# A change to a kernel

A Trainium2 kernel in raw Bass. Each change is traced through the code before it is run; then its result is given, and at the end why.

## The inputs

The reference program's inputs, by name, type and shape:

~~~text
L0_attn_x: float32 [4, 1024, 128]
L0_attn_w_down_q: float32 [64, 128]
L0_attn_w_down_kv: float32 [64, 128]
L0_attn_w_up_q: float32 [1024, 64]
L0_attn_w_up_k: float32 [1024, 64]
L0_attn_w_up_v: float32 [1024, 64]
L0_attn_w_out: float32 [128, 1024]
L0_attn_ln_scale: float32 [128]
L0_attn_ln_bias: float32 [128]
L0_ffn_router_kernel_DE: float32 [128, 8]
L0_ffn_kernel_gating_EDF: float32 [8, 128, 256]
L0_ffn_kernel_up_EDF: float32 [8, 128, 256]
L0_ffn_kernel_down_EFD: float32 [8, 256, 128]
~~~

## The kernel

This version passes the check below. Parts that the changes do not touch are left out, as marked.

~~~python
from contextlib import ExitStack
from itertools import count
import numpy as np
import concourse.bass as bass
from concourse import mybir
F32 = mybir.dt.float32
F32R = mybir.dt.float32r
F16 = mybir.dt.float16
BF16 = mybir.dt.bfloat16
U32 = mybir.dt.uint32
ALU = mybir.AluOpType
ACT = mybir.ActivationFunctionType
AX = mybir.AxisListType.X
P = 128
B, S, D = 4, 1024, 128
H, DH = 16, 64
E, F = 8, 256
LN_EPS = 1e-5
ROPE_BASE = 10000.0
SCALE = 1.0 / 8.0
TILES = S // P
HALF = 512
CHUNKS = S // HALF
PAIRS = H // 2
STEPS = 16
FT = F // P
VW = 130
VLO = VW - DH
WBLOCKS = 5
LAST = PAIRS * B - 1
EXPERT_UNITS = CHUNKS * E
TURNS = EXPERT_UNITS * FT
ROUTE_TURNS = (22, 24, 25, 26, 27, 28, 29, 30)
SPLIT_LAG = 2
DOWN_LAG = 4
HALF_TILES = HALF // P
ROUTE = 17
FEED = ([("proj", a, c, swap) for a in range(2) for c in range(CHUNKS) for swap in range(2)]
        + [("value", 0, c, 0) for c in range(CHUNKS)]
        + [("max", 0, t, c) for t in range(TILES) for c in range(CHUNKS)]
        + [("max", 1, t, c) for t in range(2) for c in range(CHUNKS)] + [("turn", 0, 0, 0)]
        + [("max", 1, t, c) for t in range(2, TILES) for c in range(CHUNKS)] + [("turn", 1, 0, 0)])
NFEED = len(FEED)
LAST_MAX = [("max", a, TILES - 1, CHUNKS - 1) for a in range(2)]
FEED_AT = {job: n for n, job in enumerate(FEED)}
ATTN = [("attn", 0, c, 0) for c in range(CHUNKS)]
OUT = [("out", 0, c, 0) for c in range(CHUNKS)]
FEED_IN = {0: FEED[0:3], 1: FEED[3:6], 2: FEED[6:8], 3: FEED[8:10], 4: FEED[10:12], 5: FEED[12:16], 6: FEED[16:18],
           7: FEED[18:22], 8: FEED[22:24], 9: FEED[24:27], 10: FEED[27:30], 11: FEED[30:33], 12: FEED[33:36],
           13: FEED[36:39], 14: FEED[39:43], 15: FEED[43:44]}
FINISH_IN = {6: ATTN, 8: OUT}
SCORE_BANKS, JOB_BANKS = 3, 3
KEY_TILES = 2 * STEPS
WEIGHTS_STEP, WOUT_STEP = 4, 12
POOL_STEPS = (4, 6, 7, 8, 10, 11, 12, 14)
DVE_STEPS = tuple(s for s in range(STEPS) if s not in POOL_STEPS)
LAG = 2
def jobs_in(step, feeds, finishes):
    return (FINISH_IN.get(step, []) if finishes else []) + (FEED_IN.get(step, []) if feeds else [])
IN_ORDER = [job for step in range(STEPS) for job in jobs_in(step, True, True)]
BANK_OF = {job: n % JOB_BANKS for n, job in enumerate(IN_ORDER)}
def low_parts_done(step):
    own = POOL_STEPS if step % STEPS in POOL_STEPS else DVE_STEPS
    return own is POOL_STEPS, len(own) * (step // STEPS) + own.index(step % STEPS) + 1
def program(nc, x, w_pairs, w_out, w_down, ln_scale, ln_bias, router, w_gate, w_up, w_dn,
            rope_cos, rope_sin, identity, expert_rows, expert_ids, out):
    with ExitStack() as ctx:
        def sb(name, shape, dt=F32, where=ctx):
            return where.enter_context(nc.sbuf_tensor(name, shape, dt))
        def sem(name):
            return ctx.enter_context(nc.semaphore(name))
        psum = ctx.enter_context(nc.psum_tensor("psum", [P, 8, HALF], F32))
        score_ps = [psum[:, i] for i in range(SCORE_BANKS)]
        bank = [psum[:, SCORE_BANKS + i] for i in range(JOB_BANKS)]
        outacc = psum[:, 6:8]
        latent_ps = [psum[:, 2 * i:2 * i + 2] for i in range(2)]
        turn_ps = psum[:, 4:6]
        gate_ps = [psum[:, i] for i in range(2)]
        up_ps = [psum[:, 2 + i] for i in range(2)]
        wrow_ps = psum[:, 4]
        down_ps = psum[:, 5]
        side_ps = [psum[:, 6 + i] for i in range(2)]
        def flat(t):
            return t.rearrange("p a n -> p (a n)")
        ident = sb("ident", [P, P])
        eps = sb("eps", [P, 1])
        spare = sb("spare", [P, 16])
        raw_two = sb("raw_two", [P, 2 * E * F])
        x_front = raw_two[:].rearrange("p (t d) -> p t d", d=D)
        oacc = sb("oacc", [D, B, S])
        moments_x = sb("moments_x", [P, B * TILES, 2])
        rstd_x = sb("rstd_x", [P, B * TILES])
        stats = sb("stats", [P, TILES, 6])
        moments = sb("moments", [P, TILES, 2])
        sdev = sb("sdev", [P, TILES])
        rstd = sb("rstd", [P, TILES])
        with ExitStack() as phase:
            def sb1(name, shape, dt=F32):
                return sb(name, shape, dt, phase)
            cos_sb = sb1("cos_sb", [P, S])
            sin_sb = sb1("sin_sb", [P, S])
            scale_sb = sb1("scale_sb", [P, 1])
            bias_sb = sb1("bias_sb", [P, 1])
            wd_sb = sb1("wd_sb", [D, 4 * DH])
            c_both = [[sb1(f"c_both{i}{b}", [P, S], F32R) for b in range(B)] for i in range(2)]
            w_raw = sb1("w_raw", [P, WBLOCKS, P])
            w_hi = sb1("w_hi", [P, WBLOCKS, P], F32R)
            w_lo = sb1("w_lo", [P, WBLOCKS, P], F32R)
            wo_raw = sb1("wo_raw", [P, D])
            wo_hi = sb1("wo_hi", [P, D], F32R)
            wo_lo = sb1("wo_lo", [P, D], F32R)
            vsl = [sb1(f"vsl{i}", [P, TILES, 2, VW], F16) for i in range(2)]
            t_sin = [sb1(f"t_sin{i}", [P, HALF]) for i in range(2)]
            rot = [sb1(f"rot{i}", [P, S]) for i in range(2)]
            qk_hi = [sb1(f"qk_hi{i}", [P, S], F32R) for i in range(2)]
            q_both = [[sb1(f"q_both{i}{h}", [P, S], F32R) for h in range(2)] for i in range(2)]
            k_twice = [[sb1(f"k_twice{i}{h}", [P, S], F32R) for h in range(2)] for i in range(2)]
            q_max = [sb1(f"q_max{h}", [DH + 2, S], F32R) for h in range(2)]
            k_ones = [sb1(f"k_ones{h}", [DH + 2, S], F32R) for h in range(2)]
            row_max = [sb1(f"row_max{h}", [P, CHUNKS, TILES]) for h in range(2)]
            max_all = [sb1(f"max_all{h}", [P, TILES]) for h in range(2)]
            max_parts = [sb1(f"max_parts{h}", [P, 2 * TILES], F32R) for h in range(2)]
            max_turned = [sb1(f"max_turned{h}", [2 * TILES, P], F32R) for h in range(2)]
            probs = [sb1(f"probs{i}", [P, 2, HALF]) for i in range(4)]
            probs_lo = [sb1(f"probs_lo{i}", [P, 2, HALF], F16) for i in range(4)]
            o_sb = [sb1(f"o_sb{i}", [P, 2, 2, VW]) for i in range(2)]
            o_sum = [sb1(f"o_sum{i}", [P, 4, DH]) for i in range(2)]
            o_rden = [sb1(f"o_rden{i}", [P, 4]) for i in range(2)]
            attn = sb1("attn", [P, TILES, P])
            aT_hi = sb1("aT_hi", [P, S], F32R)
            aT_lo = sb1("aT_lo", [P, S], F32R)
            n_front = probs[0][:].rearrange("p a (t d) -> p (a t) d", d=D)
            hT = rot[0]
            var_y = sb1("var_y", [P, TILES])
            rstd_y = sb1("rstd_y", [P, TILES])
            sdev_y = sb1("sdev_y", [P, TILES])
        router_sb = sb("router_sb", [D, E])
        ids_sb = sb("ids_sb", [P, TILES, E])
        rows_in = sb("rows_in", [2 * E, E * P])
        rows_r = sb("rows_r", [2 * E, E * P], F32R)
        x_all = sb("x_all", [P, B * TILES, D])
        raw_down = sb("raw_down", [P, E * FT * D])
        stage = [raw_two[:, 0:E * F], raw_two[:, E * F:2 * E * F], raw_down[:]]
        wg_hi = sb("wg_hi", [D, E * F], F32R)
        wg_lo = sb("wg_lo", [D, E * F], F32R)
        wu_hi = sb("wu_hi", [D, E * F], F32R)
        wu_lo = sb("wu_lo", [D, E * F], F32R)
        wn_hi = sb("wn_hi", [P, E * FT * D], F32R)
        wn_lo = sb("wn_lo", [P, E * FT * D], F32R)
        ln_st = [sb(f"ln_st{k}", [P, TILES, 6]) for k in range(3)]
        ln_mv = [sb(f"ln_mv{k}", [P, TILES, 2]) for k in range(3)]
        ln_dev = [sb(f"ln_dev{k}", [P, TILES]) for k in range(3)]
        ln_inv = [sb(f"ln_inv{k}", [P, TILES]) for k in range(3)]
        out_shift = sb("out_shift", [P, TILES])
        o_now = sb("o_now", [D, S])
        y_sb = sb("y_sb", [P, TILES, D])
        res_sb = sb("res_sb", [P, TILES, D])
        n1_sb = sb("n1_sb", [P, TILES, D])
        z_sb = sb("z_sb", [P, TILES, D])
        moe_sb = sb("moe_sb", [P, TILES, D])
        nf_sb = sb("nf_sb", [P, TILES, D])
        zT = sb("zT", [D, S])
        zT_hi = sb("zT_hi", [D, S], F32R)
        zT_lo = sb("zT_lo", [D, S], F32R)
        lg = sb("lg", [P, TILES, E])
        lmax = sb("lmax", [P, TILES])
        lexp = sb("lexp", [P, TILES, E])
        lsum = sb("lsum", [P, TILES])
        lrec = sb("lrec", [P, TILES])
        pr = sb("pr", [P, TILES, E])
        top = sb("top", [P, TILES, 8])
        top_at = sb("top_at", [P, TILES, 8], U32)
        top_f = sb("top_f", [P, TILES, 8])
        gap = sb("gap", [P, TILES])
        egap = sb("egap", [P, TILES])
        eden = sb("eden", [P, TILES])
        w_1 = sb("w_1", [P, TILES])
        w_2 = sb("w_2", [P, TILES])
        hot_1 = sb("hot_1", [P, TILES, E])
        hot_2 = sb("hot_2", [P, TILES, E])
        hot_w1 = sb("hot_w1", [P, TILES, E])
        hot_w2 = sb("hot_w2", [P, TILES, E])
        wfull = sb("wfull", [P, TILES, E])
        w_high = sb("w_high", [P, TILES, E], F32R)
        w_both = sb("w_both", [P, TILES, 2 * E])
        wT = sb("wT", [2 * E, S], F32R)
        act_sb = [sb(f"act_sb{i}", [P, HALF]) for i in range(2)]
        wrow_sb = [sb(f"wrow_sb{i}", [P, HALF]) for i in range(2)]
        actw_sb = [sb(f"actw_sb{i}", [P, HALF]) for i in range(2)]
        fuse = [sb(f"fuse{i}", [P, HALF]) for i in range(4)]
        f_hi = [sb(f"f_hi{i}", [P, HALF], F32R) for i in range(4)]
        f_lo = [sb(f"f_lo{i}", [P, HALF], F32R) for i in range(4)]
        dT = sb("dT", [D, HALF])
        consts_in, fills_done, x_in = sem("consts_in"), sem("fills_done"), sem("x_in")
        x_first, x_rest = sem("x_first"), sem("x_rest")
        ln_stats, ln_moments, ln_sdev, ln_rstd = sem("ln_stats"), sem("ln_moments"), sem("ln_sdev"), sem("ln_rstd")
        ln_steps, y_sdev, ln_y_inverse, n_ready = sem("ln_steps"), sem("y_sdev"), sem("ln_y_inverse"), sem("n_ready")
        n_turned, h_done = sem("n_turned"), sem("h_done")
        c_ready, c_hi_done, c_lo_done = sem("c_ready"), sem("c_hi_done"), sem("c_lo_done")
        raw_in, w_hi_done, w_done, v_hi_done = sem("raw_in"), sem("w_hi_done"), sem("w_done"), sem("v_hi_done")
        wo_in, wo_hi_done, wo_done = sem("wo_in"), sem("wo_hi_done"), sem("wo_done")
        aux_ready, aux_taken = sem("aux_ready"), sem("aux_taken")
        out_ready, out_taken, aT_hi_done = sem("out_ready"), sem("out_taken"), sem("aT_hi_done")
        rope_sum, qk_hi_done, qk_lo_done = sem("rope_sum"), sem("qk_hi_done"), sem("qk_lo_done")
        both_in = [sem("both_in0"), sem("both_in1")]
        score_in = [sem("score_in0"), sem("score_in1")]
        max_whole = sem("max_whole")
        max_hi, max_split = sem("max_hi"), sem("max_split")
        rows_put = [sem("rows_put0"), sem("rows_put1")]
        scores_ready, probs_done = sem("scores_ready"), sem("probs_done")
        lo_dve, lo_pool = sem("lo_dve"), sem("lo_pool")
        pv_done, o_copied, o_recip, o_added, o_done = (
            sem("pv_done"), sem("o_copied"), sem("o_recip"), sem("o_added"), sem("o_done"))
        o_moved, o_turned, y_done, res_done, x1_done = (
            sem("o_moved"), sem("o_turned"), sem("y_done"), sem("res_done"), sem("x1_done"))
        econsts_in, rows_done = sem("econsts_in"), sem("rows_done")
        stage_in = [sem(f"stage_in{i}") for i in range(3)]
        stage_hi, stage_lo = sem("stage_hi"), sem("stage_lo")
        st_done, mv_done, dev_done, inv_done = (
            [sem(f"{name}{k}") for k in range(3)] for name in ("st_done", "mv_done", "dev_done", "inv_done"))
        n1_done, z_done, nf_done = sem("n1_done"), sem("z_done"), sem("nf_done")
        z_turned, z_copied, z_hi_done, z_lo_done = sem("z_turned"), sem("z_copied"), sem("z_hi_done"), sem("z_lo_done")
        logits_ready, route_dve, route_act = sem("logits_ready"), sem("route_dve"), sem("route_act")
        w_turned, wT_done = sem("w_turned"), sem("wT_done")
        gate_ready, wrow_ready, up_ready, down_done = (
            sem("gate_ready"), sem("wrow_ready"), sem("up_ready"), sem("down_done"))
        act_done, wrow_done, actw_done = sem("act_done"), sem("wrow_done"), sem("actw_done")
        fuse_done, f_hi_done, f_lo_done = sem("fuse_done"), sem("f_hi_done"), sem("f_lo_done")
        dT_done, d_turned, d_taken, result_done, stored = (
            sem("dT_done"), sem("d_turned"), sem("d_taken"), sem("result_done"), sem("stored"))
        experts = [(w_gate, wg_hi, wg_lo), (w_up, wu_hi, wu_lo), (w_dn, wn_hi, wn_lo)]
        first_consts = ((ident, identity), (cos_sb, rope_cos), (sin_sb, rope_sin), (scale_sb, ln_scale),
                        (bias_sb, ln_bias), (wd_sb, w_down))
        expert_consts = ((router_sb, router), (ids_sb, expert_ids), (rows_in, expert_rows))
        block = ctx.enter_context(nc.Block())
        def batch_of(t, b):
            return t[:, bass.ds(b * TILES, TILES), :]
        def in_dram(t, b):
            return t[bass.ds(b, 1)].rearrange("b (t p) d -> p (b t) d", p=P)
        @block.sync
        def _(sp):
            for dst, src in first_consts:
                sp.dma_start(dst[:], src).then_inc(consts_in, 16)
            for b in range(B):
                sp.dma_start(batch_of(x_front, b), in_dram(x, b)).then_inc(x_in, 16)
            def load_weights(pair):
                sp.dma_start(w_raw[:], w_pairs[bass.ds(pair, 1)].rearrange("a p c n -> p (a c) n")).then_inc(raw_in, 16)
                sp.dma_start(wo_raw[:], w_out[bass.ds(pair, 1)].rearrange("a p n -> (a p) n")).then_inc(wo_in, 16)
            load_weights(0)
            def put(dst, src, h, signal):
                sp.dma_start(dst.bitcast(F32), src[h * DH:(h + 1) * DH, :].bitcast(F32)).then_inc(signal, 16)
            def feed(n, par, first):
                sp.wait_ge(qk_hi_done, 2 * n + 2)
                for h in range(2):
                    put(q_both[par][h][0:DH, :], qk_hi[0], h, both_in[h])
                    put(k_twice[par][h][0:DH, :], qk_hi[1], h, both_in[h])
                    put(k_twice[par][h][DH:P, :], qk_hi[1], h, both_in[h])
                    if h == 0:
                        sp.wait_ge(qk_lo_done, 2 * n + 1)
                    put(q_both[par][h][DH:P, :], rot[0], h, both_in[h])
                sp.wait_ge(qk_lo_done, 2 * n + 2)
                for h in range(2):
                    if not first:
                        sp.wait_ge(scores_ready, n * KEY_TILES - (KEY_TILES // 2) * (1 - h))
                    put(q_max[h][0:DH, :], qk_hi[0], h, score_in[h])
                    put(k_ones[h][0:DH, :], rot[1], h, score_in[h])
                    sp.wait_ge(aux_taken, n * NFEED + (FEED_AT[("turn", h, 0, 0)] + 1))
                    for part in range(2):
                        sp.dma_start(q_max[h][DH + part:DH + part + 1, :].bitcast(F32),
                                     max_turned[h][part * TILES:(part + 1) * TILES, :].bitcast(F32)).then_inc(rows_put[h], 16)
            feed(0, 0, True)
            feed(1, 1, False)
            sp.wait_ge(n_ready, B)
            for n in range(2):
                sp.dma_start(stage[n], experts[n][0]).then_inc(stage_in[n], 16)
            with sp.Fori(0, PAIRS - 1) as pair:
                sp.wait_ge(w_done, pair + 1)
                sp.wait_ge(wo_done, pair + 1)
                load_weights(pair + 1)
                for k in range(2, B + 2):
                    feed(pair * B + k, k % 2, False)
            for n in range(PAIRS * B - B + 2, PAIRS * B):
                feed(n, n % 2, False)
            sp.wait_ge(out_taken, 4 * PAIRS * B)
            sp.dma_start(batch_of(x_all, 0), in_dram(x, 0)).then_inc(x_first, 16)
            for dst, src in expert_consts:
                sp.dma_start(dst[:], src).then_inc(econsts_in, 16)
            sp.dma_start(stage[2], experts[2][0]).then_inc(stage_in[2], 16)
            for b in range(1, B):
                sp.dma_start(batch_of(x_all, b), in_dram(x, b)).then_inc(x_rest, 16)
            with sp.Fori(0, B) as b:
                sp.wait_ge(result_done, b + 1)
                sp.dma_start(in_dram(out, b), batch_of(x_all, b)).then_inc(stored, 16)
            sp.wait_ge(stored, 16 * B)
        @block.tensor
        def _(pe):
            def free(n, m, before):
                if before in ATTN:
                    pe.wait_ge(out_taken, 4 * m + (ATTN.index(before) + 1))
                elif before in OUT:
                    pe.wait_ge(out_taken, 4 * m + (OUT.index(before) + 3))
                elif before is not None:
                    pe.wait_ge(aux_taken, n * NFEED + (FEED_AT[before] + 1))
            def feed_job(n, b, bank, which):
                kind, a, t, c = which
                if kind == "proj":
                    for w in (w_hi, w_lo):
                        mm = pe.matmul(bank, w[:, 2 * a + c, :], c_both[a][b][:, t * HALF:(t + 1) * HALF],
                                       start=w is w_hi, stop=w is w_lo)
                elif kind == "value":
                    for i in range(HALF // P):
                        for w in (w_hi, w_lo):
                            k0 = t * HALF + i * P
                            mm = pe.matmul(bank[:, i * P:(i + 1) * P], c_both[1][b][:, k0:k0 + P], w[:, 4, :],
                                           start=w is w_hi, stop=w is w_lo)
                elif kind == "max":
                    if which == ("max", 0, 0, 0):
                        pe.wait_ge(qk_hi_done, 2 * n + 2)
                    rows = slice(a * DH, (a + 1) * DH)
                    mm = pe.matmul(bank, qk_hi[0][rows, t * P:(t + 1) * P], qk_hi[1][rows, c * HALF:(c + 1) * HALF],
                                   start=True, stop=True)
                else:
                    pe.wait_ge(max_split, 2 * n + (a + 1))
                    mm = pe.transpose(bank[0:2 * TILES, 0:P], max_parts[a][:].bitcast(F32), ident[:])
                mm.then_inc(aux_ready, 1)
            def turn_attention(m, bank, c):
                pe.wait_ge(o_done, m * 4 + (3 + c))
                for t in range(HALF // P):
                    mm = pe.transpose(bank[:, t * P:(t + 1) * P], attn[:, c * (HALF // P) + t, :], ident[:])
                mm.then_inc(out_ready, 1)
            def project_out(m, bank, c):
                pe.wait_ge(out_taken, 4 * m + (c + 1))
                for k, (w, a) in enumerate(((wo_hi, aT_hi), (wo_lo, aT_hi), (wo_hi, aT_lo))):
                    mm = pe.matmul(bank, w[:], a[:, c * HALF:(c + 1) * HALF], start=k == 0, stop=k == 2)
                mm.then_inc(out_ready, 1)
            def score(g, par, s, i, first):
                h, qh, kp = s // 8, s % 8 // 4, s % 4
                tile = 2 * s + i
                at = tile % SCORE_BANKS
                if tile >= SCORE_BANKS:
                    pe.wait_ge(probs_done, g * KEY_TILES + (tile - SCORE_BANKS + 1))
                elif not first:
                    pe.wait_ge(probs_done, g * KEY_TILES - ((KEY_TILES - 1 - at) % SCORE_BANKS))
                if i == 0 and s % 8 == 0:
                    pe.wait_ge(both_in[h], 64 * g + 64)
                    pe.wait_ge(score_in[h], 32 * g + 32)
                    pe.wait_ge(rows_put[h], 32 * g + 32)
                k0 = (2 * kp + i) * P
                pe.matmul(score_ps[at], k_twice[par][h][:, k0:k0 + P],
                          q_both[par][h][:, qh * HALF:(qh + 1) * HALF], start=True, stop=False)
                mm = pe.matmul(score_ps[at], k_ones[h][:, k0:k0 + P],
                               q_max[h][:, qh * HALF:(qh + 1) * HALF], start=False, stop=True)
                mm.then_inc(scores_ready, 1)
            def values(g, par, s, i, first):
                t = s % STEPS
                h, kp = t // 8, t % 4
                pool, count = low_parts_done(s)
                if i == 0:
                    if s == 0:
                        pe.wait_ge(aux_taken, g * NFEED + (FEED_AT[("value", 0, 1, 0)] + 1))
                    if kp == 0 and not (first and s == 0):
                        pe.wait_ge(o_copied, g * 4 + s // 4)
                    pe.wait_ge(lo_pool if pool else lo_dve, g * len(POOL_STEPS if pool else DVE_STEPS) + count)
                high = probs[t % 4][:, i, :].bitcast(BF16).rearrange("p (n two) -> p n two", two=2)
                v = vsl[par][:, 2 * kp + i, h, :]
                for q in range(4):
                    acc = outacc[:, q // 2, q % 2 * VW:(q % 2 + 1) * VW]
                    opens = kp == 0 and i == 0 and q % 2 == 0
                    pe.matmul(acc, high[:, q * P:(q + 1) * P, 1], v, start=opens, stop=False, skip_group_check=True)
                    mm = pe.matmul(acc[:, 0:VLO], probs_lo[t % 4][:, i, q * P:(q + 1) * P], v[:, 0:VLO],
                                   start=False, stop=kp == 3 and i == 1, skip_group_check=True)
                if i == 1:
                    mm.then_inc(pv_done, 1)
            def attend(g, b, pair, feeds, finishes):
                par = b % 2
                in_bank = {BANK_OF[job]: (g, job) for job in FEED}
                for s in range(STEPS):
                    jobs = jobs_in(s, feeds, finishes)
                    for k in range(4):
                        if k < 2:
                            score(g, par, s, k, not finishes)
                        elif s >= LAG or finishes:
                            values(g, par if s >= LAG else 1 - par, s - LAG, k - 2, not finishes)
                        if k < len(jobs):
                            which, at = jobs[k], BANK_OF[jobs[k]]
                            free(in_bank[at][0], g - 1, in_bank[at][1])
                            if which in ATTN:
                                turn_attention(g - 1, bank[at], which[2])
                            elif which in OUT:
                                if which == OUT[0] and b == 1:
                                    pe.wait_ge(wo_done, pair + 1)
                                project_out(g - 1, bank[at], which[2])
                            else:
                                if which == FEED[0] and b == B - 1:
                                    pe.wait_ge(w_done, pair + 2)
                                feed_job(g + 1, (b + 1) % B, bank[at], which)
                            in_bank[at] = (g + 1, which)
            pe.wait_ge(consts_in, 16 * len(first_consts))
            pe.wait_ge(fills_done, 1)
            for b in range(B):
                pe.wait_ge(n_ready, b + 1)
                if b:
                    pe.wait_ge(h_done, b)
                for t in range(TILES):
                    mm = pe.transpose(flat(turn_ps)[:, t * P:(t + 1) * P], n_front[:, t, :], ident[:])
                mm.then_inc(n_turned, 1)
                pe.wait_ge(h_done, b + 1)
                if b:
                    pe.wait_ge(c_lo_done, 2 * b)
                for i in range(2):
                    for c in range(CHUNKS):
                        mm = pe.matmul(latent_ps[i][:, c, :], wd_sb[:, i * P:(i + 1) * P], hT[:, c * HALF:(c + 1) * HALF],
                                       start=True, stop=True)
                    mm.then_inc(c_ready, 1)
            pe.wait_ge(c_lo_done, 2 * B)
            pe.wait_ge(w_done, 1)
            in_bank = {}
            for which in FEED:
                at = BANK_OF[which]
                free(0, None, in_bank.get(at))
                feed_job(0, 0, bank[at], which)
                in_bank[at] = which
            attend(0, 0, 0, True, False)
            with pe.Fori(0, PAIRS - 1) as pair:
                for b in range(1, B):
                    attend(pair * B + b, b, pair, True, True)
                attend(pair * B + B, 0, pair + 1, True, True)
            for b in range(1, B):
                attend(LAST - (B - 1 - b), b, PAIRS - 1, b < B - 1, True)
            for s in range(STEPS, STEPS + LAG):
                for i in range(2):
                    values(LAST, (B - 1) % 2, s - LAG, i, False)
            free(None, LAST - 1, OUT[-1])
            for c in range(CHUNKS):
                turn_attention(LAST, bank[BANK_OF[ATTN[c]]], c)
            for c in range(CHUNKS):
                project_out(LAST, bank[BANK_OF[OUT[c]]], c)
            def turn_tokens(side, src, at, signal):
                for t in range(HALF_TILES):
                    mm = pe.transpose(side_ps[side][:, t * P:(t + 1) * P], src(at * HALF_TILES + t), ident[:])
                mm.then_inc(signal, 1)
            def channels(t):
                return o_now[:, t * P:(t + 1) * P]
            def normed(t):
                return z_sb[:, t, :]
            def expert_sums(t):
                return dT[:, t % HALF_TILES * P:(t % HALF_TILES + 1) * P]
            def router_logits(n):
                pe.wait_ge(z_copied, CHUNKS * n + CHUNKS)
                for t in range(TILES):
                    mm = pe.matmul(side_ps[0][:, t * E:(t + 1) * E], zT[:, t * P:(t + 1) * P], router_sb[:],
                                   start=True, stop=True)
                mm.then_inc(logits_ready, 1)
            def turn_routing(n):
                pe.wait_ge(route_dve, ROUTE * n + ROUTE)
                for c in range(CHUNKS):
                    for t in range(HALF_TILES):
                        mm = pe.transpose(side_ps[1 - c][0:2 * E, t * P:(t + 1) * P],
                                          w_both[:, c * HALF_TILES + t, :], ident[:])
                    mm.then_inc(w_turned, 1)
            def hidden(dst, w_hi, w_lo, e, ft, c):
                f0 = e * F + ft * P
                for k, (w, z) in enumerate(((w_hi, zT_hi), (w_lo, zT_hi), (w_hi, zT_lo))):
                    mm = pe.matmul(dst, w[:, f0:f0 + P], z[:, c * HALF:(c + 1) * HALF], start=k == 0, stop=k == 2)
                return mm
            def down(b, v, first=False):
                c, e, ft = v % TURNS // (E * FT), v % (E * FT) // FT, v % FT
                if e == 0 and ft == 0 and not (first and c == 0):
                    pe.wait_ge(dT_done, CHUNKS * b + c)
                pe.wait_ge(f_lo_done, TURNS * b + (v + 1))
                w0 = (e * FT + ft) * D
                for k, (w, f) in enumerate(((wn_hi, f_hi), (wn_lo, f_hi), (wn_hi, f_lo))):
                    mm = pe.matmul(down_ps, w[:, w0:w0 + D], f[v % 4][:],
                                   start=e == 0 and ft == 0 and k == 0, stop=e == E - 1 and ft == FT - 1 and k == 2)
                mm.then_inc(down_done, 1)
            def spread_weights(b, u, first):
                c, e = u // E, u % E
                if e == 0:
                    pe.wait_ge(wT_done, CHUNKS * b + (c + 1))
                if not first:
                    pe.wait_ge(wrow_done, EXPERT_UNITS * b + u)
                pe.matmul(wrow_ps, rows_r[:, e * P:(e + 1) * P], wT[:, c * HALF:(c + 1) * HALF],
                          start=True, stop=True).then_inc(wrow_ready, 1)
            def expert_turns(b, first, front):
                n = b + 1
                for v in range(TURNS):
                    c, u, e, ft = v // (E * FT), v // FT, v % (E * FT) // FT, v % FT
                    if v % (E * FT) == 0:
                        pe.wait_ge(z_lo_done, CHUNKS * b + (c + 1))
                    if not first or v >= 2:
                        pe.wait_ge(act_done, TURNS * b + (v - 1))
                    hidden(gate_ps[v % 2], wg_hi, wg_lo, e, ft, c).then_inc(gate_ready, 1)
                    if v == 0:
                        spread_weights(b, 0, first)
                    if ft == FT - 1 and v < TURNS - 1:
                        spread_weights(b, u + 1, False)
                    if not first or v >= 2:
                        pe.wait_ge(fuse_done, TURNS * b + (v - 1))
                    hidden(up_ps[v % 2], wu_hi, wu_lo, e, ft, c).then_inc(up_ready, 1)
                    if not first or v >= DOWN_LAG:
                        down(b, v - DOWN_LAG, first)
                    if v == 2 and front:
                        pe.wait_ge(o_moved, n + 1)
                        pe.wait_ge(wT_done, CHUNKS * b + 2)
                        turn_tokens(1, channels, 0, o_turned)
                        turn_tokens(0, channels, 1, o_turned)
                    if v == 6 and not first:
                        pe.wait_ge(res_done, CHUNKS * n + 2) if front else pe.wait_ge(wT_done, CHUNKS * b + 2)
                        pe.wait_ge(dT_done, CHUNKS * b)
                        turn_tokens(0, expert_sums, 1, d_turned)
                    if v == 19 and front:
                        if not first:
                            pe.wait_ge(d_taken, CHUNKS * b)
                        pe.wait_ge(z_done, CHUNKS * n + 1)
                        turn_tokens(0, normed, 0, z_turned)
                    if v == 20 and front:
                        pe.wait_ge(res_done, CHUNKS * n + 2)
                        pe.wait_ge(z_done, CHUNKS * n + 2)
                        turn_tokens(1, normed, 1, z_turned)
                    if v == 21 and front:
                        router_logits(n)
                    if v == 24:
                        pe.wait_ge(z_copied, CHUNKS * n + 2) if front else pe.wait_ge(wT_done, CHUNKS * b + 1)
                        pe.wait_ge(dT_done, CHUNKS * b + 1)
                        turn_tokens(1, expert_sums, 0, d_turned)
                    if v == 31 and front:
                        pe.wait_ge(d_taken, CHUNKS * b + 1)
                        turn_routing(n)
            pe.wait_ge(o_moved, 1)
            turn_tokens(1, channels, 0, o_turned)
            turn_tokens(0, channels, 1, o_turned)
            pe.wait_ge(z_done, 1)
            turn_tokens(0, normed, 0, z_turned)
            pe.wait_ge(z_done, 2)
            turn_tokens(1, normed, 1, z_turned)
            pe.wait_ge(econsts_in, 16 * len(expert_consts))
            router_logits(0)
            turn_routing(0)
            pe.wait_ge(rows_done, 1)
            pe.wait_ge(stage_lo, len(experts))
            expert_turns(0, True, True)
            with pe.Fori(0, B - 2) as i:
                expert_turns(i + 1, False, True)
            expert_turns(B - 1, False, False)
            for v in range(DOWN_LAG):
                down(B, v - DOWN_LAG)
            pe.wait_ge(dT_done, CHUNKS * B)
            turn_tokens(0, expert_sums, 1, d_turned)
        @block.scalar
        def _(act):
            def split_weights(pair):
                act.wait_ge(raw_in, 16 * pair + 16)
                act.activation(w_hi[:], w_raw[:], ACT.Copy).then_inc(w_hi_done, 1)
            def split_output(pair):
                act.wait_ge(wo_in, 16 * pair + 16)
                act.activation(wo_hi[:], wo_raw[:], ACT.Copy).then_inc(wo_hi_done, 1)
            def sdev_of(k, variances):
                act.wait_ge(ln_moments, k)
                act.activation(sdev[:], variances, ACT.Sqrt, bias=eps[:]).then_inc(ln_sdev, 1)
            def split_rotated(n, a, first):
                act.wait_ge(rope_sum, n * 4 + (2 * a + 2))
                if not first:
                    act.wait_ge(score_in[1], 32 * n)
                act.activation(qk_hi[a][:], rot[a][:], ACT.Copy).then_inc(qk_hi_done, 1)
            def split_values(n, par, c):
                which = ("value", 0, c, 0)
                tiles = HALF // P
                act.wait_ge(aux_ready, n * NFEED + (FEED_AT[which] + 1))
                act.activation(vsl[par][:, c * tiles:(c + 1) * tiles, :, 0:DH],
                               bank[BANK_OF[which]].rearrange("p (t h d) -> p t h d", h=2, d=DH),
                               ACT.Copy).then_inc(v_hi_done, 1)
            def split_attention(m, c):
                act.wait_ge(out_ready, 4 * m + (c + 1))
                act.activation(aT_hi[:, c * HALF:(c + 1) * HALF], bank[BANK_OF[ATTN[c]]], ACT.Copy).then_inc(aT_hi_done, 1)
            def exponent(g, s, i):
                tile = 2 * s + i
                act.wait_ge(scores_ready, g * KEY_TILES + (tile + 1))
                act.activation(probs[s % 4][:, i, :], score_ps[tile % SCORE_BANKS], ACT.Exp,
                               scale=SCALE).then_inc(probs_done, 1)
            def copy_out(g, s):
                act.wait_ge(pv_done, g * STEPS + (s + 1))
                act.activation(o_sb[s // 4 % 2][:].rearrange("p a q n -> p a (q n)"), outacc[:, :, 0:2 * VW],
                               ACT.Copy).then_inc(o_copied, 1)
            def normalise(g, s):
                half = s // 4
                act.wait_ge(o_added, g * 4 + (half + 1))
                act.wait_ge(o_recip, g * 4 + (half + 1))
                t = s % STEPS
                h, qh = t // 8, t % 8 // 4
                for q in range(4):
                    last = act.activation(attn[:, qh * 4 + q, h * DH:(h + 1) * DH], o_sum[half % 2][:, q, :], ACT.Copy,
                                          scale=o_rden[half % 2][:, q:q + 1])
                last.then_inc(o_done, 1)
            def lagged(g, s, finishes):
                if s % 4 == 2 and (s >= 6 or finishes):
                    copy_out(g, s - 3)
                if s % 4 == 1 and (s >= 9 or finishes):
                    normalise(g, s - 6)
# ... lines 599 to 621 left out
            split_weights(0)
            act.wait_ge(consts_in, 16 * len(first_consts))
            for b in range(B):
                if b:
# ... lines 626 to 653 left out
            def deviations(k, n):
                act.wait_ge(mv_done[k], n + 1)
                act.activation(ln_dev[k][:], ln_mv[k][:, :, 1], ACT.Sqrt, bias=eps[:]).then_inc(dev_done[k], 1)
            def copy_input(n, c):
                act.wait_ge(z_turned, CHUNKS * n + (c + 1))
                act.activation(zT[:, c * HALF:(c + 1) * HALF], side_ps[c], ACT.Copy).then_inc(z_copied, 1)
            def split_input(n, c):
                cols = slice(c * HALF, (c + 1) * HALF)
                act.wait_ge(z_copied, CHUNKS * n + 2)
                act.activation(zT_hi[:, cols], zT[:, cols], ACT.Copy).then_inc(z_hi_done, 1)
            def router_exp(n):
                act.wait_ge(route_dve, ROUTE * n + 2)
                act.activation(lexp[:], lg[:], ACT.Exp).then_inc(route_act, 1)
            def chosen_exp(n):
                act.wait_ge(route_dve, ROUTE * n + 7)
                act.activation(egap[:], gap[:], ACT.Exp).then_inc(route_act, 1)
            def copy_routing(n, c):
                act.wait_ge(w_turned, CHUNKS * n + (c + 1))
                act.activation(wT[:, c * HALF:(c + 1) * HALF], side_ps[1 - c][0:2 * E, :], ACT.Copy).then_inc(wT_done, 1)
            def copy_sums(count, chunks, alone=False):
                act.wait_ge(down_done, count)
                if not alone:
                    act.wait_ge(d_turned, chunks - 1)
                act.activation(dT[:], down_ps, ACT.Copy).then_inc(dT_done, 1)
            def normalise_output(n, quarter):
                if not quarter:
                    act.wait_ge(inv_done[2], 2 * n + 2)
                for k in range(TILES // 4):
                    t = quarter * (TILES // 4) + k
                    last = act.activation(nf_sb[:, t, :], moe_sb[:, t, :], ACT.Identity, scale=ln_inv[2][:, t:t + 1],
                                          bias=out_shift[:, t:t + 1])
                if quarter == 3:
                    last.then_inc(nf_done, 1)
            def high(b, v, first=False):
                act.wait_ge(fuse_done, TURNS * b + (v + 1))
                if not (first and v < 4):
                    act.wait_ge(down_done, TURNS * b + (v - 3))
                act.activation(f_hi[v % 4][:], fuse[v % 4][:], ACT.Copy).then_inc(f_hi_done, 1)
            def copy_weights(b, u):
                act.wait_ge(wrow_ready, EXPERT_UNITS * b + (u + 1))
                act.activation(wrow_sb[u % 2][:], wrow_ps, ACT.Copy).then_inc(wrow_done, 1)
# ... lines 695 to 762 left out
        def _(dve):
# ... lines 764 to 771 left out
            def split_weights(pair):
                dve.wait_ge(w_hi_done, pair + 1)
                dve.tensor_tensor(w_lo[:], w_raw[:], w_hi[:], ALU.subtract).then_inc(w_done, 1)
            def split_output(pair):
                dve.wait_ge(wo_hi_done, pair + 1)
                dve.tensor_tensor(wo_lo[:], wo_raw[:], wo_hi[:], ALU.subtract).then_inc(wo_done, 1)
            spares = count()
            def standing():
                at = next(spares) % 16
                dve.memset(spare[:, at:at + 1], 0.0)
            def moments_of(k, src, into, inverse):
                standing()
# ... lines 784 to 794 left out
            def normalise(src, dst, means, inverse, tiles=range(TILES)):
                for t in tiles:
                    last = dve.tensor_scalar(dst[:, t, :], src[:, t, :], means[:, t, 0:1], inverse[:, t:t + 1],
                                             ALU.subtract, ALU.mult)
                return last
# ... lines 800 to 816 left out
            def feed_job(n, par, which, first):
                at = FEED_AT[which]
                kind, a, t, c = which
                src = bank[BANK_OF[which]]
                if kind != "value":
                    dve.wait_ge(aux_ready, n * NFEED + (at + 1))
                if kind == "proj":
                    k = 2 * a + t
# ... lines 825 to 842 left out
            def negate_maxima(n, a, step):
                if step == 0:
                    dve.wait_ge(aux_taken, n * NFEED + (FEED_AT[LAST_MAX[a]] + 1))
                    dve.tensor_tensor(max_all[a][:], row_max[a][:, 0, :], row_max[a][:, 1, :], ALU.max).then_inc(max_whole, 1)
                elif step == 1:
                    dve.wait_ge(max_whole, 2 * n + (a + 1))
                    dve.tensor_scalar(max_parts[a][:, 0:TILES], max_all[a][:], -1.0, None, ALU.mult).then_inc(max_hi, 1)
                else:
                    dve.wait_ge(max_hi, 2 * n + (a + 1))
                    dve.scalar_tensor_tensor(out=max_parts[a][:, TILES:2 * TILES], in0=max_all[a][:], scalar=-1.0,
                                             in1=max_parts[a][:, 0:TILES], op0=ALU.mult, op1=ALU.subtract).then_inc(max_split, 1)
            def split_attention(m, c):
                cols = slice(c * HALF, (c + 1) * HALF)
                dve.wait_ge(aT_hi_done, CHUNKS * m + (c + 1))
                dve.tensor_tensor(aT_lo[:, cols], bank[BANK_OF[ATTN[c]]], aT_hi[:, cols], ALU.subtract).then_inc(out_taken, 1)
            def add_projected(m, b, c):
                total = oacc[:, b, c * HALF:(c + 1) * HALF]
                dve.wait_ge(out_ready, 4 * m + (c + 3))
                dve.tensor_tensor(total, bank[BANK_OF[OUT[c]]], total, ALU.add).then_inc(out_taken, 1)
            def low(g, s):
                dve.wait_ge(probs_done, g * KEY_TILES + (2 * s + 2))
                p = probs[s % 4][:].rearrange("p a n -> p (a n)")
                dve.tensor_tensor(probs_lo[s % 4][:].rearrange("p a n -> p (a n)"), p,
                                  p.bitcast(BF16).rearrange("p (n two) -> p n two", two=2)[:, :, 1],
                                  ALU.subtract).then_inc(lo_dve, 1)
            def lagged(g, s, finishes):
                if (s >= 1 or finishes) and s <= STEPS and (s - 1) % STEPS in DVE_STEPS:
                    low(g, s - 1)
                if s % 4 == 3 and (s >= 7 or finishes):
                    half = (s - 4) // 4
                    dve.wait_ge(o_copied, g * 4 + (half + 1))
                    sums = o_sb[half % 2][:].rearrange("p a q n -> p (a q) n")[:, :, DH]
                    dve.reciprocal(o_rden[half % 2][:], sums).then_inc(o_recip, 1)
# ... lines 876 to 897 left out
            split_weights(0)
            dve.wait_ge(consts_in, 16 * len(first_consts))
            for b in range(B + 1):
                if b < B:
# ... lines 902 to 907 left out
            for which in FEED:
                feed_job(0, 0, which, True)
                if which in LAST_MAX:
                    for step in range(3):
                        negate_maxima(0, LAST_MAX.index(which), step)
            attend(0, 0, 0, True, False)
            with dve.Fori(0, PAIRS - 1) as pair:
# ... lines 915 to 925 left out
            def move_projected(n):
                dve.tensor_copy(o_now[:], oacc[:, bass.ds(n, 1), :].rearrange("p a n -> p (a n)")).then_inc(o_moved, 1)
            def attention_residual(n, half):
                normalise(batch_of(x_all, n), y_sb, batch_of(moments_x, n), rstd_x[:, bass.ds(n * TILES, TILES)],
                          half_of(half)).then_inc(y_done, 1)
            def add_residual(n, c):
                tiles = slice(c * HALF_TILES, (c + 1) * HALF_TILES)
                dve.wait_ge(y_done, CHUNKS * n + (c + 1))
                dve.wait_ge(o_turned, CHUNKS * n + (c + 1))
                dve.tensor_tensor(res_sb[:, tiles, :], side_ps[1 - c].rearrange("p (t d) -> p t d", d=D), y_sb[:, tiles, :],
                                  ALU.add).then_inc(res_done, 1)
            def statistics(k, n, src, half):
                if k == 2 or k == 0 and not half:
                    standing()
                for t in range(half * HALF_TILES, (half + 1) * HALF_TILES):
                    last = dve.bn_stats(ln_st[k][:, t, :], src[:, t, :])
                if half:
                    last.then_inc(st_done[k], 1)
            def means_of(k, n):
                dve.wait_ge(st_done[k], n + 1)
                standing()
                for t in range(TILES):
                    last = dve.bn_aggr(ln_mv[k][:, t, :], ln_st[k][:, t, :])
                last.then_inc(mv_done[k], 1)
            def inverses(k, n):
                dve.wait_ge(dev_done[k], n + 1)
                dve.reciprocal(ln_inv[k][:], ln_dev[k][:]).then_inc(inv_done[k], 1)
            def output_shift(n):
                dve.wait_ge(inv_done[2], 2 * n + 1)
                dve.scalar_tensor_tensor(out=out_shift[:], in0=ln_mv[2][:, :, 0], scalar=-1.0, in1=ln_inv[2][:],
                                         op0=ALU.mult, op1=ALU.mult).then_inc(inv_done[2], 1)
            def half_of(half):
                return range(half * HALF_TILES, (half + 1) * HALF_TILES)
            def normalise_attention(n, half):
                if not half:
                    dve.wait_ge(inv_done[0], n + 1)
                normalise(res_sb, n1_sb, ln_mv[0], ln_inv[0], half_of(half)).then_inc(n1_done, 1)
            def add_tokens(n):
                x1 = batch_of(x_all, n)
                dve.wait_ge(n1_done, 2 * n + 2)
                dve.tensor_tensor(x1, x1, n1_sb[:], ALU.add).then_inc(x1_done, 1)
                dve.wait_ge(x1_done, n + 1)
            def normalise_input(n, half):
                if not half:
                    dve.wait_ge(inv_done[1], n + 1)
                normalise(batch_of(x_all, n), z_sb, ln_mv[1], ln_inv[1], half_of(half)).then_inc(z_done, 1)
            def low_input(n, c):
                cols = slice(c * HALF, (c + 1) * HALF)
                dve.wait_ge(z_hi_done, CHUNKS * n + (c + 1))
                dve.tensor_tensor(zT_lo[:, cols], zT[:, cols], zT_hi[:, cols], ALU.subtract).then_inc(z_lo_done, 1)
            def over(t):
                return t.unsqueeze(2).to_broadcast([P, TILES, E])
            def route(n, part):
                def step(ins, k):
                    ins.then_inc(route_dve, 1)
                    dve.wait_ge(route_dve, ROUTE * n + k)
# ... lines 982 to 1019 left out
            def low_hidden(b, v):
                dve.wait_ge(f_hi_done, TURNS * b + (v + 1))
                dve.tensor_tensor(f_lo[v % 4][:], fuse[v % 4][:], f_hi[v % 4][:], ALU.subtract).then_inc(f_lo_done, 1)
            def take_sums(c, side, chunks):
                dve.wait_ge(d_turned, chunks)
                dve.tensor_copy(moe_sb[:, c * HALF_TILES:(c + 1) * HALF_TILES, :].rearrange("p t d -> p (t d)"),
                                side_ps[side]).then_inc(d_taken, 1)
            def expert_turns(b, first, front):
                n = b + 1
                for v in range(TURNS):
# ... lines 1030 to 1036 left out
                    if front:
# ... lines 1038 to 1066 left out
                        if v in ROUTE_TURNS:
                            route(n, ROUTE_TURNS.index(v))
                    if v == 2:
                        low_input(b, 1)
# ... lines 1071 to 1107 left out
            for half in range(CHUNKS):
                normalise_input(0, half)
            dve.wait_ge(econsts_in, 16 * len(expert_consts))
            dve.tensor_copy(rows_r[:], rows_in[:]).then_inc(rows_done, 1)
            low_input(0, 0)
            for part in range(len(ROUTE_TURNS)):
                route(0, part)
            dve.wait_ge(x_rest, 16 * (B - 1))
# ... lines 1116 to 1128 left out
        def _(pool):
            def rope_add(n, at):
                a, t = at // 2, at % 2
                pool.wait_ge(aux_taken, n * NFEED + (FEED_AT[("proj", a, t, 1)] + 1))
                part = rot[a][:, t * HALF:(t + 1) * HALF]
                pool.tensor_tensor(part, part, t_sin[at % 2][:], ALU.add).then_inc(rope_sum, 1)
            def low_rotated(n, a):
                pool.wait_ge(qk_hi_done, 2 * n + (a + 1))
                pool.tensor_tensor(rot[a][:], rot[a][:], qk_hi[a][:].bitcast(F32), ALU.subtract).then_inc(qk_lo_done, 1)
            def low(g, s):
                pool.wait_ge(probs_done, g * KEY_TILES + (2 * s + 2))
                p = probs[s % 4][:].rearrange("p a n -> p (a n)")
                pool.tensor_tensor(probs_lo[s % 4][:].rearrange("p a n -> p (a n)"), p,
                                   p.bitcast(BF16).rearrange("p (n two) -> p n two", two=2)[:, :, 1],
                                   ALU.subtract).then_inc(lo_pool, 1)
            def add_parts(g, s):
                half = (s - 4) // 4
                pool.wait_ge(o_copied, g * 4 + (half + 1))
                sums = o_sb[half % 2][:].rearrange("p a q n -> p (a q) n")
                pool.tensor_tensor(o_sum[half % 2][:], sums[:, :, 0:DH], sums[:, :, VLO:VW], ALU.add).then_inc(o_added, 1)
            def attend(g, feeds, finishes):
                for s in range(STEPS):
                    if s % 4 == 3 and (s >= 7 or finishes):
                        add_parts(g, s)
                    if s - 1 in POOL_STEPS:
                        low(g, s - 1)
                    for at in {0: (0,), 1: (1, 2), 2: (3,)}.get(s, ()) if feeds else ():
                        rope_add(g + 1, at)
                    if feeds and s in (3, 4):
                        low_rotated(g + 1, s - 3)
            for at in range(4):
                rope_add(0, at)
            low_rotated(0, 0)
            low_rotated(0, 1)
# ... lines 1163 to 1172 left out
            def add_output(n):
                x1 = batch_of(x_all, n)
                pool.tensor_tensor(x1, x1, nf_sb[:], ALU.add).then_inc(result_done, 1)
            def expert_turns(b, first):
                for v in range(TURNS):
                    if v == 22 and not first:
                        pool.wait_ge(nf_done, b)
                    pool.wait_ge(act_done, TURNS * b + (v + 1))
                    pool.wait_ge(wrow_done, EXPERT_UNITS * b + (v // FT + 1))
                    if not first or v >= 2:
                        pool.wait_ge(fuse_done, TURNS * b + (v - 1))
                    pool.tensor_tensor(actw_sb[v % 2][:], act_sb[v % 2][:], wrow_sb[v // FT % 2][:],
                                       ALU.mult).then_inc(actw_done, 1)
                    if v == 22 and not first:
                        add_output(b - 1)
# ... lines 1188 to 1193 left out
def rope_tables():
    inv_freq = 1.0 / ROPE_BASE ** (np.arange(0, DH, 2, dtype=np.float32) / DH)
    angles = np.outer(np.arange(S, dtype=np.float32), inv_freq)
    cos = np.concatenate([np.cos(angles), np.cos(angles)], -1)[:, ::2]
    sin = np.concatenate([np.sin(angles), np.sin(angles)], -1)[:, ::2]
    cos = np.repeat(cos, 2, axis=1)
    sin = np.stack([-sin, sin], axis=-1).reshape(S, DH)
    return (np.ascontiguousarray(np.tile(cos, (1, 2)).T.astype(np.float32)),
            np.ascontiguousarray(np.tile(sin, (1, 2)).T.astype(np.float32)))
def kernel(**inputs):
# ... lines 1204 to 1207 left out
    def rows_twice(w):
        return np.concatenate([w.T, w.T], axis=0)
    def swapped(w):
        return w.reshape(H * DH // 2, 2, DH)[:, ::-1].reshape(H * DH, DH)
# ... lines 1212 to 1233 left out
    for name, value in arrays.items():
        fed[f"{name}_dram"] = np.ascontiguousarray(value)
        args[name] = nc.dram_tensor(f"{name}_dram", value.shape, _mybir.dt.from_np(value.dtype), kind="ExternalInput").ap()
    out = nc.dram_tensor("out_dram", (B, S, D), _mybir.dt.float32, kind="ExternalOutput").ap()
# ... lines 1238 to 1241 left out
~~~

## The check

Each version is built for the chip and then run in the instruction-level simulator with its race detector on. The run must end, and the outputs must be finite and agree with the reference within bounds. A version can fail by a data race, a semaphore race, a deadlock, NaN or inf, wrong values, a read of memory that it has not written, or a refusal by the build. The simulator fills memory that was never written with NaN and refuses most reads of bytes that still belong to an earlier tile. The race detector takes semaphore waits and drains, with what follows from them, as order. Queue order serves between TensorE's matmuls and transposes, except in the row-tile case below; on another engine it does not order a compute instruction's write after an earlier compute instruction's read, whatever the distance. It also counts as data races, when nothing orders them, two engines on one PSUM bank and 32-partition quadrant, reads included; two matmuls from different row tiles of one tiling mode into one bank and quadrant; and two Pool instructions in which different Q7 cores both read or both write the same 16 partitions, the cores being counted from each operand's start partition. A wait on an engine's compute instruction covers its earlier compute instructions. Most reads of SBUF or PSUM bytes last written under another tensor's name are refused, padding included.

## Change 1, to the kernel above

~~~diff
--- before.py
+++ after.py
@@ -52,7 +52,7 @@
 SCORE_BANKS, JOB_BANKS = 3, 3
 KEY_TILES = 2 * STEPS
 WEIGHTS_STEP, WOUT_STEP = 4, 12
-POOL_STEPS = (4, 6, 7, 8, 10, 11, 12, 14)
+POOL_STEPS = (4, 5, 7, 8, 9, 11, 12, 13, 15)
 DVE_STEPS = tuple(s for s in range(STEPS) if s not in POOL_STEPS)
 LAG = 2
 def jobs_in(step, feeds, finishes):
~~~

### Trace

1. The diff has one hunk, one line. `POOL_STEPS` goes from eight entries to nine: 6, 10 and 14 leave, 5, 9, 13 and 15 enter. `DVE_STEPS`, the complement, becomes (0, 1, 2, 3, 6, 10, 14), seven entries. Touched: who runs `low` for a step, hence `probs`, `probs_lo`, the semaphores `lo_dve` and `lo_pool`, and the counts from `low_parts_done`. No shapes or PSUM banks change.

2. Counts. The PE waits in `values`: `pe.wait_ge(lo_pool if pool else lo_dve, g * len(POOL_STEPS if pool else DVE_STEPS) + count)`. The factor is now 9 for Pool and 7 for DVE. For Pool, steps 4, 5, 7, 8, 9, 11, 12, 13, 15 give counts 1 to 9. For DVE, steps 0, 1, 2, 3, 6, 10, 14 give 1 to 7. The demand therefore presumes nine Pool increments and seven DVE increments per group.

3. Does DVE give seven? `lagged` runs `low(g, s - 1)` when `(s >= 1 or finishes) and s <= STEPS and (s - 1) % STEPS in DVE_STEPS`. Trips s = 1, 2, 3, 4, 7, 11, 15 handle 0, 1, 2, 3, 6, 10, 14. At s = 0 with `finishes`, (0 - 1) % 16 = 15, formerly a DVE step; it no longer is, so nothing is issued there. The caller in DVE's `attend` is left out, but the printed condition excludes step 15 whatever s is passed. Seven increments, which agrees with the factor 7.

4. Does Pool give nine? Its `attend` is printed in full: `for s in range(STEPS):` with `if s - 1 in POOL_STEPS: low(g, s - 1)`. s runs 0 to 15, so s - 1 runs -1 to 14.
   - s = 5, 6, 8, 9, 10, 12, 13, 14 handle 4, 5, 7, 8, 9, 11, 12, 13: eight increments.
   - Step 15 would need s = 16, which the range does not reach. At s = 0, s - 1 = -1, which is not in the tuple, and there is no `% STEPS` as on DVE.
   So Pool gives eight per group, and the low part of step 15 is computed by no printed line.

5. Group 0 on the PE. `attend(0, 0, 0, True, False)` issues `values` for steps 0 to 13 at s = 2 to 15. Step 4 waits `lo_pool` >= 1, step 9 waits >= 5, step 13 waits >= 8; Pool supplies these. DVE steps 6 and 10 wait >= 5 and >= 6, supplied. Group 0 passes its waits.

6. Group 1 on the PE, s = 0: `values(g, 1 - par, -2, ...)` is step 14. `low_parts_done(-2)` gives 7 * (-1) + 6 + 1 = 0, so the wait is `lo_dve` >= 7 * 1 + 0 = 7. DVE has given 7. It passes.

7. Group 1, s = 1, k = 2: `values` with s = -1 is step 15. `low_parts_done(-1)` gives 9 * (-1) + 8 + 1 = 0, so the wait is `lo_pool` >= 9. Pool has given 8 in group 0. Can a group 1 increment supply the ninth? Pool's next is `low(1, 4)`, which waits `probs_done` >= 1 * 32 + 10 = 42. By then the PE has issued group 1 scores of steps 0 and 1 only, tiles 0 to 3, so ACT's `exponent` can raise `probs_done` to at most 32 + 4 = 36. Tile 8 belongs to s = 4, behind the blocked wait on the same PE queue. Pool waits on ACT, ACT on PE scores, PE on Pool: a closed cycle.

8. Could the left-out Pool lines after `low_rotated(0, 1)` issue a `low` for step 15 between groups? They follow the definitions and hold the callers. In the passing code step 15 belonged to DVE, and an extra Pool `low` there would have upset the factor-8 count. No printed line points to one.

9. Earlier faults? `low` on Pool for step 5 writes `probs_lo[1]`, last read by PE in step 1. It waits on `probs_done` for step 5, whose scores the PE issues after `values` of step 1, and the Trainium skill's TensorE page states that MATMULs complete in program order. Step 9 and step 13 follow likewise. ACT overwriting `probs[1]` at step 9 follows PE's `lo_pool` wait for step 5. Operands lie in SBUF, which Pool may read. Closed.

10. Weighing: the missing `low` of step 15 is certain on every schedule and stops PE early in group 1, before any stale `probs_lo[3]` could be consumed. The forecast is a deadlock, with PE at `lo_pool` >= 9 and Pool at `probs_done` >= 42.

Verdict before the run: it deadlocks (chance of passing: 3 in 100).

### Result

The version deadlocked.

~~~text
DeadlockException: Deadlock detected!
simulate(): machine quiescent with 23 timeline(s) still parked — deadlock:
  core 0 I-1100: parked on SemWait { wait: SyncWait { sync_type: semaphore, id: 145, ant_name: Some("lo_pool"), wait_mode: sem_ge_reg, wait_value: None, wait_reg: Some("PE_tmp_1097") }, receive_overhead_ns: 29 }
  core 0 I-12446: parked on SemWait { wait: SyncWait { sync_type: semaphore, id: 126, ant_name: Some("aux_taken"), wait_mode: sem_ge_reg, wait_value: None, wait_reg: Some("Pool_tmp_12443") }, receive_overhead_ns: 35 }
  core 0 I-13441: parked on SemWait { wait: SyncWait { sync_type: semaphore, id: 125, ant_name: Some("aux_ready"), wait_mode: sem_ge_reg, wait_value: None, wait_reg: Some("DVE_tmp_9689") }, receive_overhead_ns: 11 }
[cut]
~~~

## Trying a fix

Trace steps 4 and 7 found this: the message's first line is the PE parked on `lo_pool` in `values`. The entry 15 set it off. Pool owes a ninth `low` in every group, the last included, so it belongs after the loop of its `attend`. The message is cut.

~~~diff
--- before.py
+++ after.py
@@ -1157,4 +1157,6 @@
                     if feeds and s in (3, 4):
                         low_rotated(g + 1, s - 3)
+                if STEPS - 1 in POOL_STEPS:
+                    low(g, STEPS - 1)
             for at in range(4):
                 rope_add(0, at)
~~~

Pool now raises `lo_pool` nine times per group, step 15 last, so every wait has its count. The new `low` waits for `probs_done` >= 32 * g + 32; the PE issues those scores before it needs step 15's low part, so no cycle forms. `probs[3]` is rewritten only after scores that follow `values` of step 15 on the PE. The remaining risk is a left-out DVE line that leaned on the old split, which weighs little. Chance of passing: 90 in 100.

The patched version passed the check.

The run bears out that the missing ninth `low` was the only obstacle the check met; the patched version was not run on a chip. The patch cures the fault: Pool now computes step 15's low part in every group, as the PE counts. No entry of the new `POOL_STEPS` is given up. Pool's `rope_add` calls of its next `attend` now queue behind that `low`. The left-out DVE lines named as a risk caused no failure.

## Why change 1 failed

Deciding rule, from the code: a `wait_ge` whose increments are never issued cannot pass. Before the change Pool's last step, 14, lay inside its loop, and DVE did step 15, its `(s - 1) % STEPS in DVE_STEPS` carrying that step into the next group. A chip would hang too (not run); the Trainium skill's page on debugging hangs lists unsatisfiable semaphore waits as a cause.

The trace in hindsight. Step 4 decided it, with step 7 for the blocked wait. Step 10 is false in "Pool at `probs_done` >= 42": by the code Pool stops earlier, in `rope_add(2, 2)`, which needs `aux_taken` >= 2·44 + 6 = 94 with 93 attainable, before it reaches `low(1, 4)`. The cycle in step 7, "Pool waits on ACT, ACT on PE scores, PE on Pool", is likewise not the one met: Pool waits on DVE, DVE on the PE's feed job 5, the PE on Pool. The counts 8 against 9 and 36 against 42 hold. Step 8 rested on left-out Pool lines; the PE parked on `lo_pool`, and the pass of the patched version with one `low` added per group, support it that no Pool `low` for step 15 is there.

To carry over. When steps move between engines that share counted semaphores, run each engine's own loop over the new list, the last step above all: one loop may wrap into the next group with `% STEPS` while the other ends short of it.
